# A change to a kernel

A Trainium2 kernel in raw Bass for eight cores. Each change is traced through the code before it is run; then its result is given, and at the end why.

## The inputs

From the reference program:

~~~python
kernel_name = 'mk_macaron_d2_jaxref_r8_d034b1'
~~~

The reference program's inputs, by name, type and shape, before any split over the cores:

~~~text
L0_attn_x: float32 [8, 256, 128]
L0_attn_Wqkv: float32 [384, 128]
L0_attn_Wproj: float32 [128, 128]
L0_attn_bproj: float32 [128]
L0_ffn_norm_g: float32 [128]
L0_ffn_norm_b: float32 [128]
L0_ffn_slot_g: float32 [128]
L0_ffn_slot_b: float32 [128]
L0_ffn_scale: float32 [1]
L0_ffn_slot_embeds: float32 [16, 64, 128]
L0_ffn_Wg: float32 [16, 128, 256]
L0_ffn_bg: float32 [16, 256]
L0_ffn_Wu: float32 [16, 128, 256]
L0_ffn_bu: float32 [16, 256]
L0_ffn_Wd: float32 [16, 256, 128]
L0_ffn_bd: float32 [16, 128]
L1_attn_Wq: float32 [128, 128]
L1_attn_Wk: float32 [128, 128]
L1_attn_Wv: float32 [128, 128]
L1_attn_Wo: float32 [128, 128]
L1_attn_bo: float32 [128]
L1_attn_proj: float32 [16, 32, 8]
L1_ffn_w1_w: float32 [512, 128]
L1_ffn_w1_s: float32 [512]
L1_ffn_w2_w: float32 [512, 128]
L1_ffn_w2_s: float32 [512]
L1_ffn_h1_w: float32 [512, 512]
L1_ffn_h1_s: float32 [512]
L1_ffn_h2_w: float32 [512, 512]
L1_ffn_h2_s: float32 [512]
L1_ffn_w3_w: float32 [128, 512]
L1_ffn_w3_s: float32 [128]
~~~

## The kernel

This version passes the check below. Parts that the changes do not touch are left out, as marked.

~~~python
from contextlib import ExitStack
import concourse.bass as bass
import concourse.mybir as mybir
import numpy as np
ALU = mybir.AluOpType
ACT = mybir.ActivationFunctionType
F32 = mybir.dt.float32
F32R = mybir.dt.float32r
BF16 = mybir.dt.bfloat16
I32 = mybir.dt.int32
U16 = mybir.dt.uint16
AX_X = mybir.AxisListType.X
AX_XY = mybir.AxisListType.XY
P = 128
CORES, SEQ, D = 8, 256, 128
PER = SEQ // P
EXPERTS, SLOTS, FE = 16, 64, 256
NSLOT = EXPERTS * SLOTS
ST = NSLOT // P
# ... lines 20 to 25 left out
HEADS, HD = 16, 8
FEAT = 32
HF = HEADS * FEAT
FG = HF // P
HG = HEADS // FG
QK_BANKS = (0, 1)
X_BANK = {"la": (6, 7), "f0": (0, 1), "fa": (4, 5)}
NORM_BANK = (3, 0)
KEY_ORDER = (1, 0)
PHI_BANK = ((0, 1), (4, 5))
VA = HG * HD + HG
HID = 512
HK = HID // P
# ... lines 39 to 43 left out
ATT_EPS = 1e-6
QK_SCALE = HD ** -0.5
MIXTURE_TILES = 14592
SLOT_BANK = ((2, 6), (3, 7))
DISP_BANK = (4, 5, 6, 4)
SUM_BANK = (7, 5, 7, 5)
ROWS_BY = ("PPAA", "VVAA")
# ... lines 51 to 57 stand in the diff
MOE_TOTALS = dict(
    LN_TOTALS, zt0=1, zt1=1, affine=1, z_full=1, logits=BANKS_L, max_s=BANKS_L, exp=ST, rz=1, disp_turned=BANKS_L,
    disp_a=BANKS_L // 2, disp_b=BANKS_L // 2, slots=BANKS_L, slots_t=BANKS_L, max_part=PER, max_turned=1, negmax_n=1, shifted=BANKS_L,
    comb=BANKS_L, gate_up=ST, biased=ST, gelu=ST // 2, hmid=ST // 2, hturned=ST, hmid_t=ST, down=ST // 2, eout=ST // 2, combined=PER, zcol=PER)
# ... lines 62 to 64 left out
TOTALS = {"m1": MOE_TOTALS, "f1": FFN_TOTALS}
# ... lines 66 to 73 left out
N_EARLY = columns(EARLY, (("ident", P), ("norm_g", 1), ("norm_b", 1), ("slot_g", 1), ("slot_b", 1), ("scale", 1)))
N_LATE = columns(LATE, (("wqkv", 3 * D), ("wproj", D), ("headmask", D), ("bproj", D), ("bo", D), ("fw", 4 * D),
                        ("wqk_rows", 2 * D), ("proj_bd", HF), ("featmask", VA), ("ffn_s", 4 * HK), ("w3_s", D), ("headcols", HEADS)))
def as32(ap):
    return ap.bitcast(F32)
def build(nc, ins, out):
    with ExitStack() as ctx:
        def sb(name, shape, dtype=F32, scope=ctx):
            return scope.enter_context(nc.sbuf_tensor(name, shape, dtype))
        sems = {}
        def sem(name):
            stage, _, what = name.partition("_")
            if stage in ("m0", "m1", "f0", "f1") and what != "x":
                name = f"{stage[0]}_{what}"
            if name not in sems:
                sems[name] = ctx.enter_context(nc.semaphore(name))
            return sems[name]
# ... lines 91 to 93 left out
        def reached(name, value):
            return sem(name), value + earlier(name)
# ... lines 96 to 100 left out
                return self.sem, 1
        first = sb("first", [P, TOKENS + N_EARLY])
        x = first[:, 0:TOKENS].rearrange("p (i d) -> p i d", i=PER)
        early = first[:, TOKENS:]
# ... lines 105 to 110 stand in the diff
        z = {st: sb(f"z_{st}", [P, PER, D]) for st in STAGES}
        bn = {st: sb(f"bn_{st}", [P, PER, 6]) for st in STAGES}
        mom = {st: sb(f"mom_{st}", [P, PER, 2]) for st in STAGES}
        var = {st: sb(f"var_{st}", [P, PER]) for st in STAGES}
        rstd = {st: sb(f"rstd_{st}", [P, PER]) for st in STAGES}
        x_bias = sb("x_bias", [P, 2, PER, D])
        w3_half = sb("w3_half", [P, D])
        den_rows = sb("den_rows", [1, P + D + HEADS])
        qk_feat = sb("qk_feat", [P, 2, HF])
# ... lines 120 to 130 left out
        zt = sb("zt", [P, SEQ], F32, moe)
# ... lines 132 to 134 left out
        disp_t = sb("disp_t", [P, ST, SEQ], F32, moe)
        disp = sb("disp", [P, BANKS_L, PER, 2 * P], F32, moe)
        comb = sb("comb", [P, ST, SEQ], F32, moe)
# ... lines 138 to 140 left out
        max_part = sb("max_part", [P, SEQ], F32, moe)
# ... lines 142 to 144 left out
        hmid_t = sb("hmid_t", [P, ST, FE], F32, moe)
        eout = sb("eout", [P, ST, D + 2], F32, moe)
        zcol = sb("zcol", [P, PER], F32, moe)
# ... lines 148 to 156 stand in the diff
        la_o = sb("la_o", [P, PER, D], F32, la)
# ... lines 158 to 164 stand in the diff
        fa_phi = sb("fa_phi", [P, 4, HF], F32, fav)
        fa_phit = sb("fa_phit", [P, PER, FG, P], F32, fav)
        fa_v = sb("fa_v", [P, PER, FG, VA], F32, fav)
        fa_eps = sb("fa_eps", [P, P], F32, fav)
        fa_kv = sb("fa_kv", [P, FG, VA], F32, fav)
        fa_den = sb("fa_den", [P, PER, HEADS], F32, fav)
        fa_o = sb("fa_o", [P, PER, D], F32, fav)
        fa_ot = sb("fa_ot", [P, SEQ], F32, fav)
        fav.close()
# ... lines 174 to 180 left out
        fz_hi = sb("fz_hi", [P, SEQ], F32R, ffn)
        fz_lo = sb("fz_lo", [P, SEQ], F32R, ffn)
# ... lines 183 to 188 left out
        ps = ctx.enter_context(nc.psum_tensor("ps", [P, 8, 512], F32))
        block = ctx.enter_context(nc.Block())
        def half(i):
            return slice(i * P, i * P + P)
        def lt(name):
            return late[:, LATE[name]]
# ... lines 195 to 202 left out
        SH = ST // 2
# ... lines 204 to 206 left out
        def _(sp):
# ... lines 208 to 214 left out
            sp.dma_start(late[:], ins["late"]).then_inc(sem("ld_late"), 16)
# ... lines 216 to 221 left out
        def _(pool):
            def reciprocal_deviation(st):
                for i in range(PER):
                    pool.wait_ge(*reached(f"{st}_var", i + 1))
                    pool.tensor_tensor(rstd[st][:, i:i + 1], var[st][:, i:i + 1], half_power[:, 0:1], ALU.pow).then_inc(sem(f"{st}_rstd"), 1)
            def affine_rows(st):
# ... lines 228 to 231 left out
                pool.wait_ge(*reached(f"{st}_z", PER))
                pool.tensor_tensor(z_gained[:], z[st][:], gain, ALU.mult).then_inc(sem(f"{st}_affine"), 1)
                pool.wait_ge(*reached(f"{st}_affine", 1))
                pool.tensor_tensor(z_full[:], z_gained[:], bias, ALU.add).then_inc(sem(f"{st}_z_full"), 1)
            def with_bias(st, k, name):
                pool.wait_ge(sem(f"{BEFORE[st]}_x"), PER)
                if k == 0:
                    pool.wait_ge(sem("ld_late"), 16)
# ... lines 240 to 242 left out
            pool.memset(den_rows[:, 0:P], 1.0).then_inc(sem("den_rows"), 1)
            pool.memset(den_rows[:, P:P + D], 0.0).then_inc(sem("den_rows"), 1)
            pool.memset(den_rows[:, P + D:], ATT_EPS).then_inc(sem("den_rows"), 1)
# ... lines 246 to 257 left out
            pool.tensor_tensor(rstd["m0"][:], var["m0"][:], half_power[:, 0:PER], ALU.pow).then_inc(sem("m0_rstd"), PER)
# ... lines 259 to 261 left out
            pool.wait_ge(sem("ld_late"), 16)
# ... lines 263 to 273 left out
            rows = fa_phi[:, 0, :].rearrange("p (h m) -> p h m", m=FEAT)
            pool.tensor_tensor(rows, rows, fa_shift[:, 0, :].unsqueeze(2).broadcast_to([P, HEADS, FEAT]), ALU.subtract).then_inc(sem("fa_subP"), 1)
            reciprocal_deviation("f1")
        @block.tensor
        def _(pe):
            def turn(dst, src):
                return pe.transpose(dst, src, ident)
# ... lines 281 to 289 left out
            def turn_tokens(st, banks):
                for i in range(PER):
                    pe.wait_ge(*reached(f"{st}_z", i + 1))
                    turn(ps[:, banks[i], 0:P], z[st][:, i, :])\
                        .then_inc(sem(f"{st}_zturned"), 1)
            def turn_slot_rows(h):
                for j in range(SH):
                    who = ROWS_BY[h][j]
                    pe.wait_ge(sem(f"slot_norm{who}{h}"), ROWS_BY[h][:j + 1].count(who))
                    mm = turn(ps[:, SLOT_BANK[h][j // 2], half(j % 2)], slot_rows[:, h * SH + j, :])
                    if j % 2:
                        mm.then_inc(sem("slot_turned"), 1)
            def moe_tensor(st):
# ... lines 303 to 317 left out
                for k in range(BANKS_L):
# ... lines 319 to 322 left out
                    if st == "m1" and k < 2:
                        pe.wait_ge(sem("qk_feat"), k + 1)
                    for h in range(2):
                        t = 2 * k + h
                        mm = pe.matmul(ps[:, k, h * SEQ:h * SEQ + SEQ], slot_t[:, half(t)], zt[:],
                                       start=h == 0, stop=False, skip_group_check=True)
                    mm.then_inc(sem(f"{st}_logits"), 1)
                def dispatch_ready(k):
                    pe.wait_ge(*reached(f"{st}_disp_b" if k < 2 else f"{st}_disp_a", k % 2 + 1))
                def turn_dispatch(k):
# ... lines 333 to 335 left out
                    for i in range(PER):
                        for h in range(2):
                            mm = turn(ps[:, DISP_BANK[k], i * SEQ + h * P:i * SEQ + h * P + P], disp_t[:, 2 * k + h, half(i)])
                    mm.then_inc(sem(f"{st}_disp_turned"), 1)
                def slots(k):
# ... lines 341 to 345 left out
                    for i in range(PER):
                        mm = pe.matmul(ps[:, SUM_BANK[k], 0:2 * P], z_full[:, i, :], disp[:, k, i, :], start=i == 0, stop=i == PER - 1)
                    mm.then_inc(sem(f"{st}_slots"), 1)
# ... lines 349 to 356 left out
                for i in range(PER):
                    mm = turn(ps[:, 6, half(i)], max_part[:, half(i)])
                mm.then_inc(sem(f"{st}_max_turned"), 1)
                slots(3)
                def shift():
# ... lines 362 to 364 left out
                    for k in range(BANKS_L):
                        for i in range(PER):
                            mm = pe.matmul(ps[:, k, :].rearrange("p (h i n) -> p i h n", h=2, i=PER)[:, i],
# ... lines 368 to 370 left out
                        mm.then_inc(sem(f"{st}_shifted"), 1)
                def gate_and_up(t):
# ... lines 373 to 378 left out
                    for e in range(2):
                        mm = pe.matmul(ps[e * SLOTS:e * SLOTS + SLOTS, 4 + t % HALF_T, :], slots_t[:, t * P + e * SLOTS:t * P + e * SLOTS + SLOTS],
                                       w_up[:, t, e * 2 * FE:e * 2 * FE + 2 * FE], start=True, stop=True)
                    mm.then_inc(sem(f"{st}_gate_up"), 1)
                def turn_hidden(t):
# ... lines 384 to 388 left out
                    for f in range(2):
                        mm = turn(ps[:, t % HALF_T, half(f)], hmid[:, t, half(f)])
                    mm.then_inc(sem(f"{st}_hturned"), 1)
                def down(t):
# ... lines 393 to 402 left out
                    for f in range(2):
                        for e in range(2):
                            rows = slice(e * SLOTS, e * SLOTS + SLOTS)
                            at = e * 2 * D + f * D
                            mm = pe.matmul(ps[rows, bank, half(t % 2)], hmid_t[:, t, f * P + e * SLOTS:f * P + e * SLOTS + SLOTS],
                                           w_down[:, t, at:at + D], start=f == 0, stop=f == 1, skip_group_check=True)
                    if t % 2:
                        mm.then_inc(sem(f"{st}_down"), 1)
                def combine(t, i):
                    pe.wait_ge(*reached(f"{st}_eout", t // 2 + 1))
                    mm = pe.matmul(ps[:, 6 + i, 0:D + 1], comb[:, t, half(i)], eout[:, t, 0:D + 1], start=t == 0, stop=t == ST - 1)
                    if t == ST - 1:
                        mm.then_inc(sem(f"{st}_combined"), 1)
# ... lines 416 to 420 left out
                    turn_hidden(t)
                for t in range(HALF_T):
                    down(t)
# ... lines 424 to 430 stand in the diff
                for t in range(HALF_T, ST):
                    down(t)
                for pair in ((4, 5), (6, 7)):
                    for i in range(PER):
                        for t in pair:
                            combine(t, i)
# ... lines 437 to 462 stand in the diff
                features_of(0)
                pe.wait_ge(sem(f"{st}_qfeat"), 1)
                pe.wait_ge(sem(f"{st}_kv"), 2)
                for i in range(PER):
                    pe.matmul(ps[:, 4 + i, 0:D + HEADS], la_feat[:, 1, half(i)], la_kv[:], start=False, stop=True, skip_group_check=True)\
                        .then_inc(sem(f"{st}_sums"), 1)
                keep_clock(1, WARM["la_sums"])
# ... lines 470 to 472 left out
                for i in range(PER):
                    pe.wait_ge(sem(f"{st}_o"), i + 1)
                    turn(ps[:, 2 + i, 0:P], la_o[:, i, :]).then_inc(sem(f"{st}_oturned"), 1)
                for i in range(PER):
                    pe.wait_ge(sem(f"{st}_ot"), i + 1)
                    pe.matmul(ps[:, X_BANK[st][i], 0:D], la_ot[:, half(i)], lt("wproj"), start=False, stop=True, skip_group_check=True)\
                        .then_inc(sem(f"{st}_projected"), 1)
                features_of(1)
                keep_clock(2, WARM[st])
            def ffn_tensor(st):
                def network(exact):
# ... lines 484 to 494 left out
                    for layer in range(2):
                        def product(k, part, o):
                            at = (W12, H1)[layer] + k * HID + o * P
                            return pe.matmul(ps[:, 4 * layer + o, 0:SEQ], w[:, at:at + P], view(part[:, layer, k, :]),
                                             start=k == 0 and part is act_hi, stop=k == HK - 1 and part is act_lo, skip_group_check=True)
                        first = ((0, "hi"), (0, "lo"), (1, "hi")) if layer == 0 else ((0, "hi"), (1, "hi"), (0, "lo"))
                        for k, name in first + ((1, "lo"), (2, "hi"), (2, "lo")):
# ... lines 502 to 506 left out
                            if st == "f0" and layer == 1 and name == "hi" and k in (1, 2):
                                pe.wait_ge(*reached(f"{st}_whole1", k))
                                residual(st, k - 1, x[:, k - 1, :])
                        pe.wait_ge(*reached(f"{st}_hi{layer}", HK))
                        pe.wait_ge(*reached(f"{st}_lo{layer}", HK))
                        for o in range(HK):
# ... lines 513 to 518 stand in the diff
                with pe.If(any_low != 0):
                    network(False)
# ... lines 521 to 527 stand in the diff
                        mm = pe.matmul(ps[:, i, 0:D], act_whole[:, 2, k, half(i)], ffw[:, H2 + k * D:H2 + k * D + D],
                                       start=k == 0 and st == "f1", stop=k == HK - 1, skip_group_check=True)
                        if k == HK - 1:
                            mm.then_inc(sem(f"{st}_last"), 1)
                if st != "f1":
                    keep_clock(2, WARM[st])
# ... lines 534 to 542 stand in the diff
                        for r in range(2):
                            at = i * P + r * 64
# ... lines 545 to 565 stand in the diff
                    pe.matmul(ps[:, 2, 0:FG * VA], fa_eps[:], va[:, i, :], start=i == 0, stop=False, skip_group_check=True)
                for n, i in enumerate(KEY_ORDER):
                    pe.wait_ge(sem(f"{st}_exp"), n + 1)
                    for g in range(FG):
                        for r in range(2):
                            at = g * P + r * 64
                            mm = pe.matmul(ps[r * 64:r * 64 + 64, 2, g * VA:g * VA + VA], fa_phi[:, i, at:at + 64],
                                           fa_v[:, i, g, :], start=False, stop=n == PER - 1, skip_group_check=True)
                mm.then_inc(sem(f"{st}_kv_sums"), 1)
                for i in range(PER):
                    pe.wait_ge(sem(f"{st}_exp"), PER + i + 1)
                    for g in range(FG):
                        mm = turn(ps[:, PHI_BANK[i][g // 2], half(g % 2)], fa_phi[:, PER + i, half(g)])
                        if g % 2:
                            mm.then_inc(sem(f"{st}_phi_turned"), 1)
                pe.wait_ge(sem(f"{st}_kv"), 1)
                for i in range(PER):
                    for side in range(2):
                        pe.wait_ge(sem(f"{st}_phit{side}"), i + 1)
                    for g in range(FG):
                        for r in range(2):
                            mm = pe.matmul(ps[r * 64:r * 64 + 64, 6 + i, g * VA:g * VA + VA], fa_phit[:, i, g, r * 64:r * 64 + 64], fa_kv[:, g, :],
                                           start=True, stop=True)
                    mm.then_inc(sem(f"{st}_sums"), 1)
# ... lines 590 to 593 left out
                for i in range(PER):
                    pe.wait_ge(sem(f"{st}_o"), i + 1)
                    turn(ps[:, i, 0:P], fa_o[:, i, :]).then_inc(sem(f"{st}_oturned"), 1)
                for i in range(PER):
                    pe.wait_ge(sem(f"{st}_ot"), i + 1)
                    pe.matmul(ps[:, X_BANK[st][i], 0:D], fa_ot[:, half(i)], fw[:, 3 * D:4 * D], start=False, stop=True, skip_group_check=True)\
                        .then_inc(sem(f"{st}_projected"), 1)
# ... lines 601 to 604 left out
        def _(act):
# ... lines 606 to 611 left out
            def keep_rows(st, i):
                before = BEFORE[st]
                act.wait_ge(*reached(f"{st}_z", i + 1))
                act.copy(x[:, i, :], ps[:, X_BANK[before][i], 0:D]).then_inc(sem(f"{before}_x"), 1)
            def moe_scalar(st):
# ... lines 617 to 622 left out
                def dispatch(k):
                    act.wait_ge(*reached(f"{st}_disp_turned", k + 1))
                    act.copy(disp[:, k].rearrange("p i n -> p (i n)"), ps[:, DISP_BANK[k], :]).then_inc(sem(f"{st}_disp_a"), 1)
                def slots_out(k):
                    act.wait_ge(*reached(f"{st}_slots", k + 1))
                    act.copy(slots_t[:, 2 * k * P:2 * k * P + 2 * P], ps[:, SUM_BANK[k], 0:2 * P]).then_inc(sem(f"{st}_slots_t"), 1)
                def combine_weights(k):
                    act.wait_ge(*reached(f"{st}_shifted", k + 1))
                    act.activation(comb[:, 2 * k:2 * k + 2, :].rearrange("p t n -> p (t n)"), ps[:, k, :], ACT.Exp).then_inc(sem(f"{st}_comb"), 1)
                if st == "m0":
# ... lines 633 to 635 left out
                    act.copy(ident_r[:], ident).then_inc(sem("ident_r"), 1)
# ... lines 637 to 641 left out
                def slots_turned_out(h):
                    act.wait_ge(sem("slot_turned"), 2 * h + 1)
                    act.activation(slot_t[:, h * 512:h * 512 + 2 * P], ps[:, SLOT_BANK[h][0], 0:2 * P], ACT.Identity,
                                   bias=slot_col[:, 1:2], scale=slot_col[:, 0:1]).then_inc(sem("slot_tA"), 1)
                def tokens_out(i):
                    act.wait_ge(*reached(f"{st}_zturned", i + 1))
                    act.activation(zt[:, half(i)], ps[:, 4 + i, 0:P], ACT.Identity, bias=early_col("norm_b"), scale=early_col("norm_g"))\
                        .then_inc(sem(f"{st}_zt{i}"), 1)
# ... lines 650 to 677 left out
                def hidden_out(t):
                    act.wait_ge(*reached(f"{st}_hturned", t + 1))
                    act.copy(hmid_t[:, t, :], ps[:, t % HALF_T, 0:FE]).then_inc(sem(f"{st}_hmid_t"), 1)
                gelu(0)
                gelu(2)
                if st == "m1":
# ... lines 684 to 689 left out
                if st == "m1":
# ... lines 691 to 693 left out
                if st == "m1":
                    for u in range(2, CHECKS):
                        low_halves(u)
                if st == "m1":
                    act.preload_act_table(ACT.Silu)
# ... lines 699 to 714 stand in the diff
                features_of(0)
                for i in range(PER):
                    act.wait_ge(sem(f"{st}_oturned"), i + 1)
# ... lines 718 to 723 stand in the diff
                    act.wait_ge(*reached(f"{st}_zturned", i + 1))
                    act.copy(fz_hi[:, half(i)], ps[:, 6 + i, 0:P]).then_inc(sem(f"{st}_zhi"), 1)
                scales = lt("ffn_s")
                def silu(o):
                    act.wait_ge(*reached(f"{st}_gate", o + 1))
                    act.activation(silu_out[:, o, :], ps[:, o, 0:SEQ], ACT.Silu, scale=scales[:, o:o + 1]).then_inc(sem(f"{st}_silu"), 1)
                def rounded(o):
                    act.wait_ge(*reached(f"{st}_mixed", o + 1))
                    act.copy(act_hi[:, 0, o, :], act_whole[:, 0, o, :]).then_inc(sem(f"{st}_hi0"), 1)
# ... lines 733 to 738 left out
                act.preload_act_table(ACT.Gelu)
                for layer in range(2):
                    for o in range(HK):
                        act.wait_ge(*reached(f"{st}_hidden{layer}", o + 1))
                        scale = scales[:, (2 + layer) * HK + o:(2 + layer) * HK + o + 1]
                        if layer == 0:
# ... lines 745 to 763 stand in the diff
                        act.wait_ge(*((sem(f"{st}_subP"), 1) if a == 0 else (sem(f"{st}_sub"), a)))
                        act.activation(fa_phi[:, a, :], fa_phi[:, a, :], ACT.Exp, scale=rstd[st][:, a % PER:a % PER + 1]).then_inc(sem(f"{st}_exp"), 1)
                for i in range(PER):
                    act.wait_ge(sem(f"{st}_rstd"), i + 1)
                act.wait_ge(sem(f"{st}_vrows"), 1)
                for i in range(PER):
                    act.mul(fa_v[:, i, :, 0:HG * HD], ps[:, 1, half(i)].rearrange("p (g d) -> p g d", g=FG), rstd[st][:, i:i + 1])\
                        .then_inc(sem(f"{st}_v"), 1)
                exponentials(KEY_ORDER)
                exponentials(range(PER, 2 * PER))
                for i in range(PER):
                    act.wait_ge(sem(f"{st}_phi_turned"), 2 * i + 1)
                    act.activation(fa_phit[:, i, 0:FG // 2].rearrange("p g n -> p (g n)"), ps[:, PHI_BANK[i][0], 0:2 * P], ACT.Identity, bias=fa_eps[:, 0:1])\
                        .then_inc(sem(f"{st}_phit0"), 1)
                act.preload_act_table(ACT.Silu)
                for i in range(PER):
                    act.wait_ge(sem(f"{st}_oturned"), i + 1)
                    act.copy(fa_ot[:, half(i)], ps[:, i, 0:P]).then_inc(sem(f"{st}_ot"), 1)
            for st in STAGES:
                {"m": moe_scalar, "l": linear_attention_scalar, "f": ffn_scalar}[st[0]](st) if st != "fa" else favor_scalar(st)
            act.wait_ge(sem("f1_x"), PER)
            act.dma_start(out.rearrange("(t p) d -> p t d", p=P)[:, 1, :], x[:, 1, :]).then_inc(sem("stored"), 16)
        @block.vector
        def _(dve):
            def rows_ready(st, i):
                before = BEFORE[st]
                if before not in X_BANK:
                    return sem(f"{before}_x"), i + 1
                return reached(f"{before}_last", i + 1) if before == "f0" else (sem(f"{before}_projected"), i + 1)
            def rows_of_x(st, i):
                before = BEFORE[st]
                return ps[:, X_BANK[before][i], 0:D] if before in X_BANK else x[:, i, :]
            def normalise(st):
                go = Steps(f"{st}_moments")
                a, b = (1.0 + LN_EPS, LN_EPS * LN_EPS) if st[0] == "m" else (1.0, LN_EPS)
                for i in range(PER):
                    dve.wait_ge(*(rows_ready(st, i)))
                    dve.bn_stats(bn[st][:, i, :], rows_of_x(st, i)).then_inc(*go.step())
# ... lines 802 to 812 stand in the diff
            def first_moments():
                go = Steps("m0_moments")
                dve.wait_ge(sem("ld_first"), 16)
                for i in range(PER):
                    dve.bn_stats(bn["m0"][:, i, :], x[:, i, :]).then_inc(*go.step())
                for i in range(PER):
                    dve.wait_ge(go.sem, i + 1)
                    dve.bn_aggr(mom["m0"][:, i, :], bn["m0"][:, i, :]).then_inc(*go.step())
                dve.wait_ge(go.sem, go.n)
                dve.tensor_scalar(var["m0"][:], mom["m0"][:, :, 1], 1.0 + LN_EPS, LN_EPS * LN_EPS, ALU.mult, ALU.add).then_inc(sem("m0_var"), PER)
# ... lines 823 to 826 left out
            def slot_moments(h):
# ... lines 828 to 832 left out
                dve.tensor_scalar(slot_r[:, 0, cut], slot_stat[:, cut, 1], LN_EPS, None, ALU.add).then_inc(sem("slot_var"), 1)
            def slots_turned_out(h):
                dve.wait_ge(sem("slot_turned"), 2 * h + 2)
                dve.wait_ge(sem("slot_col"), 2)
                dve.tensor_scalar(slot_t[:, h * 512 + 2 * P:h * 512 + 512], ps[:, SLOT_BANK[h][1], 0:2 * P], slot_col[:, 0:1], slot_col[:, 1:2],
                                  ALU.mult, ALU.add).then_inc(sem("slot_tV"), 1)
            def token_out(st, i):
                dve.wait_ge(*reached(f"{st}_zturned", i + 1))
                dve.tensor_scalar(zt[:, half(i)], ps[:, 4 + i, 0:P], early_col("norm_g"), early_col("norm_b"), ALU.mult, ALU.add)\
                    .then_inc(sem(f"{st}_zt{i}"), 1)
# ... lines 843 to 856 left out
            def slot_columns():
                dve.wait_ge(sem("ld_first"), 16)
                for k, name in enumerate(("slot_g", "slot_b")):
                    dve.tensor_tensor(slot_col[:, k:k + 1], early_col(name), early_col("scale"), ALU.mult).then_inc(sem("slot_col"), 1)
            def moe_vector(st):
                if st == "m0":
# ... lines 863 to 869 left out
                    scaled(st)
# ... lines 871 to 873 left out
                    slot_shift(1)
                    slot_norms(1)
                    logit_maximum(st, 0)
# ... lines 877 to 883 stand in the diff
                    token_out(st, 1)
                    for k in range(BANKS_L):
                        logit_maximum(st, k)
# ... lines 887 to 890 left out
                for i in range(PER):
                    dve.tensor_reduce(max_part[:, half(i)], ps[:, 0:BANKS_L, :].rearrange("p k (h i n) -> p i n k h", h=2, i=PER)[:, i],
# ... lines 893 to 895 left out
                dve.tensor_reduce(negmax_n[:], ps[:, 6, 0:SEQ].rearrange("p (i s) -> p i s", i=PER), AX_X, ALU.max, negate=True)\
# ... lines 897 to 903 left out
                def mix(t):
                    dve.wait_ge(*reached(f"{st}_gelu", t // 2 + 1))
                    at = t % HALF_T
                    dve.tensor_tensor(hmid[:, t:t + 2, :], gate_up_of(t, 2, slice(FE, 2 * FE)), gate[:, at:at + 2, :], ALU.mult).then_inc(sem(f"{st}_hmid"), 1)
                def experts_out(t):
                    dve.wait_ge(*reached(f"{st}_down", t // 2 + 1))
                    dve.tensor_tensor(eout[:, t:t + 2, 0:D], ps[:, 4 + t // 2 % 2, 0:2 * D].rearrange("p (t d) -> p t d", t=2),
                                      w_down[:, t:t + 2, DOWN_BIAS:], ALU.add).then_inc(sem(f"{st}_eout"), 1)
# ... lines 912 to 921 left out
                if st == "m1":
# ... lines 923 to 926 left out
                if st == "m1":
# ... lines 928 to 931 left out
                if st == "m1":
                    dve.wait_ge(sem("la_x"), PER)
                for i in range(PER):
                    dve.wait_ge(*reached(f"{st}_combined", i + 1))
                    dve.reciprocal(zcol[:, i:i + 1], ps[:, 6 + i, D:D + 1]).then_inc(sem(f"{st}_zcol"), 1)
# ... lines 937 to 961 stand in the diff
                for i in range(PER):
                    dve.wait_ge(sem(f"{st}_divide"), i + 1)
                    dve.tensor_tensor(la_o[:, i, :].rearrange("p (h d) -> p h d", d=HD), ps[:, 4 + i, 0:D].rearrange("p (h d) -> p h d", d=HD),
                                      la_den[:, i, :].unsqueeze(2).broadcast_to([P, HEADS, HD]), ALU.mult).then_inc(sem(f"{st}_o"), 1)
            def ffn_vector(st):
                def low(layer, o, ready):
                    dve.wait_ge(*reached(f"{st}_hi{layer}", o + 1))
                    dve.wait_ge(*reached(f"{st}_{ready}", o + 1))
                    dve.tensor_tensor(act_lo[:, layer, o, :], act_whole[:, layer, o, :], as32(act_hi[:, layer, o, :]), ALU.subtract)\
                        .then_inc(sem(f"{st}_lo{layer}"), 1)
                normalise(st)
                scaled(st)
                for i in range(PER):
                    dve.wait_ge(*reached(f"{st}_zhi", i + 1))
                    dve.tensor_tensor(fz_lo[:, half(i)], ps[:, 6 + i, 0:P], as32(fz_hi[:, half(i)]), ALU.subtract).then_inc(sem(f"{st}_zlo"), 1)
                scales = lt("ffn_s")
                for o in range(HK):
                    dve.wait_ge(*reached(f"{st}_up", o + 1))
                    dve.wait_ge(*reached(f"{st}_silu", o + 1))
                    dve.scalar_tensor_tensor(act_whole[:, 0, o, :], ps[:, 4 + o, 0:SEQ], scales[:, HK + o:HK + o + 1], silu_out[:, o, :],
                                             ALU.mult, ALU.mult).then_inc(sem(f"{st}_mixed"), 1)
                    if o >= 1:
                        low(0, o - 1, "mixed")
# ... lines 985 to 992 stand in the diff
                    low(1, o, "whole1")
                if st == "f1":
                    dve.wait_ge(sem("fa_x"), PER)
                for i in range(PER if st == "f1" else 0):
                    dve.wait_ge(*reached(f"{st}_last", i + 1))
                    dve.tensor_tensor(x[:, i, :], ps[:, i, 0:D], x[:, i, :], ALU.add).then_inc(sem(f"{st}_x"), 1)
            def favor_vector(st):
                def by_head(ap):
                    return ap.rearrange("p (h m) -> p h m", m=FEAT)
                def maximum(a):
                    dve.wait_ge(sem(f"{st}_xw"), a + 1)
                    dve.tensor_reduce(fa_max[:, a, :], by_head(ps[:, 4 + a, :]), AX_X, ALU.max).then_inc(sem(f"{st}_max"), 1)
                def shift(a):
# ... lines 1006 to 1008 left out
                    dve.wait_ge(sem(f"{st}_rstd"), i + 1)
                    dve.scalar_tensor_tensor(fa_shift[:, a, :], ps[:, NORM_BANK[a // PER], i * HEADS:i * HEADS + HEADS], rstd[st][:, i:i + 1],
                                             fa_max[:, a, :], ALU.mult, ALU.add).then_inc(sem(f"{st}_shift"), 1)
                def subtract(a):
                    dve.wait_ge(sem(f"{st}_shift"), a + 1)
# ... lines 1014 to 1021 stand in the diff
                shift(1)
                subtract(1)
                for step in (maximum, shift, subtract):
# ... lines 1025 to 1027 left out
                dve.tensor_tensor(fa_kv[:], ps[:, 2, 0:FG * VA].rearrange("p (g v) -> p g v", g=FG), lt("featmask").unsqueeze(1).broadcast_to([P, FG, VA]),
                                  ALU.mult).then_inc(sem(f"{st}_kv"), 1)
# ... lines 1030 to 1032 left out
                for i in range(PER):
                    dve.wait_ge(sem(f"{st}_phi_turned"), 2 * i + 2)
                    dve.tensor_scalar(fa_phit[:, i, FG // 2:].rearrange("p g n -> p (g n)"), ps[:, PHI_BANK[i][1], 0:2 * P], ATT_EPS, None, ALU.add)\
                        .then_inc(sem(f"{st}_phit1"), 1)
                for i in range(PER):
                    dve.wait_ge(sem(f"{st}_sums"), i + 1)
                    dve.tensor_scalar(den[i], sums[i][:, :, HG * HD:], ATT_EPS * FEAT, None, ALU.add).then_inc(*go.step())
# ... lines 1040 to 1042 left out
                    dve.tensor_tensor(fa_o[:, i, :].rearrange("p (g h d) -> p g h d", g=FG, h=HG),
                                      sums[i][:, :, 0:HG * HD].rearrange("p g (h d) -> p g h d", h=HG),
                                      den[i].unsqueeze(3).broadcast_to([P, FG, HG, HD]), ALU.mult).then_inc(sem(f"{st}_o"), 1)
            for st in STAGES:
                {"m": moe_vector, "l": linear_attention_vector, "f": ffn_vector}[st[0]](st) if st != "fa" else favor_vector(st)
def arrange(a):
# ... lines 1049 to 1052 left out
    rows = lambda m, k: np.ascontiguousarray(m.reshape(k, P, -1).transpose(1, 0, 2).reshape(P, -1))
# ... lines 1054 to 1084 left out
def kernel(**inputs):
# ... lines 1086 to 1091 left out
    tokens = a["L0_attn_x"].reshape(CORES, PER, P, D).transpose(0, 2, 1, 3).reshape(CORES, P, TOKENS)
# ... lines 1093 to 1098 left out
~~~

## The check

Each version is built for the chip and then run in the instruction-level simulator with its race detector on. The run must end, and the outputs must be finite and agree with the reference within bounds. A version can fail by a data race, a semaphore race, a deadlock, NaN or inf, wrong values, a read of memory that it has not written, or a refusal by the build. The simulator fills memory that was never written with NaN and refuses most reads of bytes that still belong to an earlier tile. The race detector takes semaphore waits and drains, with what follows from them, as order. Queue order serves between TensorE's matmuls and transposes, except in the row-tile case below; on another engine it does not order a compute instruction's write after an earlier compute instruction's read, whatever the distance. It also counts as data races, when nothing orders them, two engines on one PSUM bank and 32-partition quadrant, reads included; two matmuls from different row tiles of one tiling mode into one bank and quadrant; and two Pool instructions in which different Q7 cores both read or both write the same 16 partitions, the cores being counted from each operand's start partition. A wait on an engine's compute instruction covers its earlier compute instructions. Most reads of SBUF or PSUM bytes last written under another tensor's name are refused, padding included.

## Change 1, to the kernel above

~~~diff
--- before.py
+++ after.py
@@ -51,7 +51,7 @@
 TOKENS = PER * D
 CHECKS = 4
 HALF_T = ST // 2
-WARM = {"start": 4, "tokens": 4, "rows": 2, "slots": 2, "m0": 3, "la_sums": 2, "la": 4, "m1": 3, "f0": 4, "fa_sums": 2, "fa": 9}
+WARM = {"start": 4, "tokens": 4, "rows": 2, "slots": 2, "m0": 0, "la_sums": 2, "la": 4, "m1": 2, "f0": 1, "fa_sums": 2, "fa": 9}
 STAGES = ("m0", "la", "m1", "f0", "fa", "f1")
 BEFORE = dict(zip(STAGES, ("ld",) + STAGES[:-1]))
 LN_TOTALS = dict(moments=2 * PER, var=PER, rstd=PER, z=PER, zturned=PER)
@@ -105,6 +105,7 @@
         late = sb("late", [P, N_LATE])
         ident = early[:, EARLY["ident"]]
         ident_r = sb("ident_r", [P, P], F32R)
+        centre = sb("centre", [P, P])
         norm_rows = sb("norm_rows", [P, 2 * D])
         half_power = sb("half_power", [P, ST // 2])
         zeros = sb("zeros", [P, 512])
@@ -148,9 +149,10 @@
         moe.close()
         la = ExitStack()
         la_zt = sb("la_zt", [P, SEQ], F32, la)
+        la_xt = sb("la_xt", [P, SEQ], F32, la)
         la_v = sb("la_v", [P, PER, D + 2], F32, la)
         la_exp = sb("la_exp", [P, 2, SEQ], F32, la)
-        la_min = sb("la_min", [P, 2, SEQ], F32, la)
+        la_relu = sb("la_relu", [P, 2, SEQ], F32, la)
         la_feat = sb("la_feat", [P, 2, SEQ], F32, la)
         la_kv = sb("la_kv", [P, D + HEADS], F32, la)
         la_den = sb("la_den", [P, PER, HEADS], F32, la)
@@ -158,7 +160,7 @@
         la_ot = sb("la_ot", [P, SEQ], F32, la)
         la.close()
         fav = ExitStack()
-        fa_zt = sb("fa_zt", [P, SEQ], F32, fav)
+        fa_xt = sb("fa_xt", [P, SEQ], F32, fav)
         fa_sq = sb("fa_sq", [P, 2, SEQ], F32, fav)
         fa_max = sb("fa_max", [P, 4, HEADS], F32, fav)
         fa_shift = sb("fa_shift", [P, 4, HEADS], F32, fav)
@@ -424,7 +426,7 @@
                 for t in range(HALF_T, ST):
                     turn_hidden(t)
                 if st == "m0":
-                    pe.wait_ge(sem("twos"), 1)
+                    pe.wait_ge(sem("filled"), 1)
                 for t in range(HALF_T):
                     for i in range(PER):
                         combine(t, i)
@@ -437,26 +439,35 @@
                     if st == "m1" and pair[0] == 4:
                         pe.wait_ge(sem("inexact_max"), 1)
                         turn(ps[0:1, 4, 0:P], inexact_max[:, 0:1]).then_inc(sem("inexact_turned"), 1)
+                if st == "m0":
+                    pe.wait_ge(sem("ld_late"), 16)
+                    pe.wait_ge(sem("filled"), 2)
+                    pe.matmul(ps[:, 1, 0:2 * D], centre[:], lt("wqkv")[:, D:3 * D], start=True, stop=True).then_inc(sem("centred"), 1)
+                else:
+                    pe.matmul(ps[:, 3, 0:3 * D], centre[:], lt("fw")[:, 0:3 * D], start=True, stop=True).then_inc(sem("centred"), 1)
                 keep_clock_long(2, WARM[st])
             def linear_attention_tensor(st):
                 def features_of(k):
                     pe.matmul(ps[:, QK_BANKS[k], :], lt("wqk_rows")[:, k * D:k * D + D], lt("proj_bd"), start=True, stop=True).then_inc(sem("qk_feat_ps"), 1)
+                wqkv, fw = lt("wqkv"), lt("fw")
+                for i in range(PER):
+                    pe.wait_ge(sem("m0_x"), i + 1)
+                    turn(ps[:, 4 + i, 0:P], x[:, i, :]).then_inc(sem(f"{st}_xturned"), 1)
+                for k in range(2):
+                    mm = pe.matmul(ps[:, 6, half(k)], fw[:, k * D:k * D + D], centre[:], start=True, stop=True)
+                mm.then_inc(sem("centred"), 1)
+                for i in range(PER):
+                    pe.wait_ge(sem(f"{st}_xt"), i + 1)
+                    pe.matmul(ps[:, 2 + i, 0:2 * D], la_xt[:, half(i)], wqkv[:, D:3 * D], start=True, stop=True).then_inc(sem(f"{st}_keys"), 1)
+                pe.wait_ge(sem("den_rows"), 3)
+                for i in range(PER):
+                    pe.matmul(ps[:, 4 + i, 0:D + HEADS], den_rows[:, 0:P], den_rows[:, P:], start=True, stop=False, skip_group_check=True)
                 turn_tokens(st, (0, 7))
-                pe.wait_ge(sem("ld_late"), 16)
-                wqkv = lt("wqkv")
-                for i in range(PER):
-                    pe.wait_ge(sem(f"{st}_zt"), i + 1)
-                    pe.matmul(ps[:, 2 + i, 0:D], la_zt[:, half(i)], wqkv[:, D:2 * D], start=True, stop=True).then_inc(sem(f"{st}_keys"), 1)
+                pe.wait_ge(sem(f"{st}_zt"), PER)
                 pe.matmul(ps[:, 1, 0:SEQ], wqkv[:, 0:D], la_zt[:], start=True, stop=True).then_inc(sem(f"{st}_queries"), 1)
-                for i in range(PER):
-                    mm = pe.matmul(ps[:, 7, half(i)], la_zt[:, half(i)], wqkv[:, 2 * D:3 * D], start=True, stop=True)
-                mm.then_inc(sem(f"{st}_values"), 1)
-                pe.wait_ge(sem("den_rows"), 3)
-                for i in range(PER):
-                    pe.matmul(ps[:, 4 + i, 0:D + HEADS], den_rows[:, 0:P], den_rows[:, P:], start=True, stop=False, skip_group_check=True)
-                pe.wait_ge(sem(f"{st}_v"), 1)
-                pe.wait_ge(sem("la_ones"), 1)
-                for i in range(PER):
+                pe.wait_ge(sem("filled"), 3)
+                for i in range(PER):
+                    pe.wait_ge(sem(f"{st}_v"), i + 1)
                     pe.wait_ge(sem(f"{st}_kfeat"), i + 1)
                     mm = pe.matmul(ps[:, 6, 0:D + 1], la_feat[:, 0, half(i)], la_v[:, i, 0:D + 1], start=i == 0, stop=i == PER - 1)
                 mm.then_inc(sem(f"{st}_kv_sums"), 1)
@@ -513,6 +524,7 @@
                             product(HK - 1, act_hi, o)
                             product(HK - 1, act_lo, o).then_inc(sem(f"{st}_hidden{layer}"), 1)
                 if st == "f0":
+                    pe.wait_ge(sem("weights"), 3)
                     pe.wait_ge(sem("inexact"), 1)
                     pe.wait_ge(sem("ffw_hi"), 16)
                 any_low = pe.value_load(inexact[:], min_val=0, max_val=1)
@@ -521,7 +533,7 @@
                 with pe.If(any_low == 0):
                     network(True)
                 if st == "f0":
-                    pe.wait_ge(sem("w3_scaled"), 1)
+                    pe.wait_ge(sem("w3_scaled"), 2)
                 for k in range(HK):
                     pe.wait_ge(*reached(f"{st}_whole2", k + 1))
                     for i in range(PER):
@@ -534,9 +546,9 @@
             def favor_tensor(st):
                 fw = lt("fw")
                 def transposed(k):
-                    pe.matmul(ps[:, 0, 0:SEQ], fw[:, k * D:k * D + D], fa_zt[:], start=True, stop=True).then_inc(sem(f"{st}_qk"), 1)
+                    pe.matmul(ps[:, 0, 0:SEQ], fw[:, k * D:k * D + D], fa_xt[:], start=True, stop=True).then_inc(sem(f"{st}_qk"), 1)
                 def features(a):
-                    pe.matmul(ps[:, 4 + a, :], fa_zt[:, half(a % 2)], qk_feat[:, a // 2, :], start=True, stop=True).then_inc(sem(f"{st}_xw"), 1)
+                    pe.matmul(ps[:, 4 + a, :], fa_xt[:, half(a % 2)], qk_feat[:, a // 2, :], start=True, stop=True).then_inc(sem(f"{st}_xw"), 1)
                 def norms(k):
                     pe.wait_ge(sem(f"{st}_sq"), k + 1)
                     for i in range(PER):
@@ -545,21 +557,24 @@
                             mm = pe.matmul(ps[r * 64:r * 64 + 64, NORM_BANK[k], i * HEADS:i * HEADS + HEADS], fa_sq[:, k, at:at + 64],
                                            lt("headcols"), start=True, stop=True)
                     mm.then_inc(sem(f"{st}_norms"), 1)
-                turn_tokens(st, (6, 7))
-                pe.wait_ge(sem(f"{st}_zt"), 1)
+                for i in range(PER):
+                    pe.wait_ge(sem("f0_x"), i + 1)
+                    turn(ps[:, 6 + i, 0:P], x[:, i, :]).then_inc(sem(f"{st}_xturned"), 1)
+                pe.wait_ge(sem(f"{st}_xt"), 1)
                 features(0)
-                pe.wait_ge(sem(f"{st}_zt"), PER)
+                pe.wait_ge(sem(f"{st}_xt"), PER)
+                pe.wait_ge(*reached(f"{st}_var", PER))
                 transposed(0)
                 features(1)
                 norms(0)
                 features(2)
                 transposed(1)
                 for i in range(PER):
-                    mm = pe.matmul(ps[:, 1, half(i)], fa_zt[:, half(i)], fw[:, 2 * D:3 * D], start=True, stop=True)
+                    mm = pe.matmul(ps[:, 1, half(i)], fa_xt[:, half(i)], fw[:, 2 * D:3 * D], start=True, stop=True)
                 mm.then_inc(sem(f"{st}_vrows"), 1)
                 features(3)
                 norms(1)
-                pe.wait_ge(sem("fa_const"), 2)
+                pe.wait_ge(sem("filled"), 5)
                 pe.wait_ge(sem(f"{st}_v"), PER)
                 va = fa_v[:].rearrange("p i g v -> p i (g v)")
                 for i in range(PER):
@@ -699,16 +714,31 @@
                 else:
                     act.preload_act_table(ACT.Exp)
             def linear_attention_scalar(st):
-                for i in range(PER):
+                def key_exponentials(i):
+                    act.wait_ge(sem(f"{st}_keys"), i + 1)
+                    act.wait_ge(sem(f"{st}_rstd"), i + 1)
+                    act.activation(la_exp[:, 0, half(i)], ps[:, 2 + i, 0:D], ACT.Exp, scale=rstd[st][:, i:i + 1]).then_inc(sem(f"{st}_kexp"), 1)
+                def values(i):
+                    act.mul(la_v[:, i, 0:D], ps[:, 2 + i, D:2 * D], rstd[st][:, i:i + 1]).then_inc(sem(f"{st}_v"), 1)
+                def turned_out(i):
                     act.wait_ge(sem(f"{st}_zturned"), i + 1)
                     act.copy(la_zt[:, half(i)], ps[:, 7 * i, 0:P]).then_inc(sem(f"{st}_zt"), 1)
-                for i in range(PER):
-                    act.wait_ge(sem(f"{st}_keys"), i + 1)
-                    act.activation(la_exp[:, 0, half(i)], ps[:, 2 + i, 0:D], ACT.Exp).then_inc(sem(f"{st}_kexp"), 1)
+                act.wait_ge(sem("centred"), 1)
+                act.copy(lt("wqkv")[:, D:3 * D], ps[:, 1, 0:2 * D]).then_inc(sem("weights"), 1)
+                for i in range(PER):
+                    act.wait_ge(sem(f"{st}_xturned"), i + 1)
+                    act.copy(la_xt[:, half(i)], ps[:, 4 + i, 0:P]).then_inc(sem(f"{st}_xt"), 1)
+                act.wait_ge(sem("centred"), 2)
+                act.copy(lt("wqk_rows"), ps[:, 6, 0:2 * D]).then_inc(sem("weights"), 1)
+                key_exponentials(0)
+                values(0)
+                turned_out(0)
+                key_exponentials(1)
+                turned_out(1)
+                values(1)
                 act.wait_ge(sem(f"{st}_queries"), 1)
                 act.activation(la_exp[:, 1, :], ps[:, 1, 0:SEQ], ACT.Exp).then_inc(sem(f"{st}_qexp"), 1)
-                act.wait_ge(sem(f"{st}_values"), 1)
-                act.copy(la_v[:, :, 0:D], ps[:, 7, 0:SEQ].rearrange("p (i c) -> p i c", i=PER)).then_inc(sem(f"{st}_v"), 1)
+                act.activation(la_relu[:, 1, :], ps[:, 1, 0:SEQ], ACT.Relu).then_inc(sem(f"{st}_qrelu"), 1)
                 def features_of(k):
                     act.wait_ge(sem("qk_feat_ps"), k + 1)
                     act.mul(qk_feat[:, k, :], ps[:, QK_BANKS[k], :], QK_SCALE).then_inc(sem("qk_feat"), 1)
@@ -718,6 +748,9 @@
                     act.copy(la_ot[:, half(i)], ps[:, 2 + i, 0:P]).then_inc(sem(f"{st}_ot"), 1)
                 features_of(1)
             def ffn_scalar(st):
+                if st == "f0":
+                    act.wait_ge(sem("centred"), 3)
+                    act.copy(lt("fw")[:, 0:3 * D], ps[:, 3, 0:3 * D]).then_inc(sem("weights"), 1)
                 for i in range(PER):
                     if st == "f1":
                         keep_rows(st, i)
@@ -745,19 +778,20 @@
                             act.activation(act_hi[:, 1, o, :], ps[:, o, 0:SEQ], ACT.Gelu, scale=scale).then_inc(sem(f"{st}_hi1"), 1)
                         act.activation(act_whole[:, layer + 1, o, :], ps[:, 4 * layer + o, 0:SEQ], ACT.Gelu, scale=scale)\
                             .then_inc(sem(f"{st}_whole{layer + 1}"), 1)
-                if st == "f0":
-                    act.preload_act_table(ACT.Exp)
             def favor_scalar(st):
                 for i in range(PER):
-                    keep_rows(st, i)
-                    act.wait_ge(sem(f"{st}_zturned"), i + 1)
-                    act.copy(fa_zt[:, half(i)], ps[:, 6 + i, 0:P]).then_inc(sem(f"{st}_zt"), 1)
+                    act.wait_ge(*reached("f0_last", i + 1))
+                    act.copy(x[:, i, :], ps[:, X_BANK["f0"][i], 0:D]).then_inc(sem("f0_x"), 1)
+                for i in range(PER):
+                    act.wait_ge(sem(f"{st}_xturned"), i + 1)
+                    act.copy(fa_xt[:, half(i)], ps[:, 6 + i, 0:P]).then_inc(sem(f"{st}_xt"), 1)
                 def squares(k):
                     act.wait_ge(sem(f"{st}_qk"), k + 1)
                     act.activation(fa_sq[:, k, :], ps[:, 0, 0:SEQ], ACT.Square, scale=QK_SCALE * 0.5 ** 0.5).then_inc(sem(f"{st}_sq"), 1)
                 squares(0)
                 act.wait_ge(sem(f"{st}_max"), 1)
                 act.copy(fa_phi[:, 0, :], ps[:, 4, :]).then_inc(sem(f"{st}_copied"), 1)
+                act.preload_act_table(ACT.Exp)
                 squares(1)
                 def exponentials(tiles):
                     for a in tiles:
@@ -802,11 +836,9 @@
                     dve.wait_ge(go.sem, go.n)
                     dve.bn_aggr(mom[st][:, i, :], bn[st][:, i, :]).then_inc(*go.step())
                     dve.wait_ge(go.sem, go.n)
-                    if st == "fa":
-                        dve.tensor_scalar(z[st][:, i, :], rows_of_x(st, i), mom[st][:, i, 0:1], None, ALU.subtract).then_inc(sem(f"{st}_z"), 1)
                     dve.tensor_scalar(var[st][:, i:i + 1], mom[st][:, i, 1:2], a, b, ALU.mult, ALU.add).then_inc(sem(f"{st}_var"), 1)
-            def scaled(st):
-                for i in range(PER):
+            def scaled(st, *tiles):
+                for i in tiles or range(PER):
                     dve.wait_ge(*reached(f"{st}_rstd", i + 1))
                     dve.tensor_scalar(z[st][:, i, :], rows_of_x(st, i), mom[st][:, i, 0:1], rstd[st][:, i:i + 1], ALU.subtract, ALU.mult)\
                         .then_inc(sem(f"{st}_z"), 1)
@@ -877,7 +909,8 @@
                     slots_turned_out(1)
                     for k in range(1, BANKS_L):
                         logit_maximum(st, k)
-                    dve.memset(eout[:, :, D:D + 2], 2.0).then_inc(sem("twos"), 1)
+                    dve.memset(eout[:, :, D:D + 2], 2.0).then_inc(sem("filled"), 1)
+                    dve.tensor_scalar(centre[:], ident, 1.0 / D, None, ALU.subtract).then_inc(sem("filled"), 1)
                 else:
                     normalise(st)
                     scaled(st)
@@ -937,25 +970,30 @@
                     dve.wait_ge(*reached(f"{st}_zcol", i + 1))
                     dve.scalar_tensor_tensor(x[:, i, :], ps[:, 6 + i, 0:D], zcol[:, i:i + 1], x[:, i, :], ALU.mult, ALU.add).then_inc(sem(f"{st}_x"), 1)
             def linear_attention_vector(st):
+                def positive_keys(i):
+                    dve.wait_ge(sem(f"{st}_keys"), i + 1)
+                    dve.tensor_scalar(la_relu[:, 0, half(i)], ps[:, 2 + i, 0:D], rstd[st][:, i:i + 1], 0.0, ALU.mult, ALU.max)\
+                        .then_inc(sem(f"{st}_krelu"), 1)
                 def key_features(i):
                     dve.wait_ge(sem(f"{st}_kexp"), i + 1)
-                    dve.tensor_scalar(la_min[:, 0, half(i)], la_exp[:, 0, half(i)], 1.0, None, ALU.min).then_inc(sem(f"{st}_kmin"), 1)
-                    dve.wait_ge(sem(f"{st}_kmin"), i + 1)
-                    dve.scalar_tensor_tensor(la_feat[:, 0, half(i)], ps[:, 2 + i, 0:D], 0.0, la_min[:, 0, half(i)], ALU.max, ALU.add)\
+                    dve.wait_ge(sem(f"{st}_krelu"), i + 1)
+                    dve.scalar_tensor_tensor(la_feat[:, 0, half(i)], la_exp[:, 0, half(i)], 1.0, la_relu[:, 0, half(i)], ALU.min, ALU.add)\
                         .then_inc(sem(f"{st}_kfeat"), 1)
                 normalise(st)
-                scaled(st)
-                dve.memset(la_v[:, :, D:D + 2], 1.0).then_inc(sem("la_ones"), 1)
-                for i in range(PER):
-                    key_features(i)
-                dve.wait_ge(sem(f"{st}_qexp"), 1)
-                dve.tensor_scalar(la_min[:, 1, :], la_exp[:, 1, :], 1.0, None, ALU.min).then_inc(sem(f"{st}_qmin"), 1)
-                dve.wait_ge(sem(f"{st}_qmin"), 1)
-                dve.scalar_tensor_tensor(la_feat[:, 1, :], ps[:, 1, 0:SEQ], 0.0, la_min[:, 1, :], ALU.max, ALU.add).then_inc(sem(f"{st}_qfeat"), 1)
+                scaled(st, 0)
+                positive_keys(0)
+                scaled(st, 1)
+                dve.memset(la_v[:, :, D:D + 2], 1.0).then_inc(sem("filled"), 1)
+                key_features(0)
+                positive_keys(1)
+                key_features(1)
                 dve.wait_ge(sem("ld_late"), 16)
                 dve.wait_ge(sem(f"{st}_kv_sums"), 1)
                 dve.tensor_scalar(la_kv[:, D:D + HEADS], lt("headcols"), ps[:, 6, D:D + 1], None, ALU.mult).then_inc(sem(f"{st}_kv"), 1)
                 dve.tensor_tensor(la_kv[:, 0:D], ps[:, 6, 0:D], lt("headmask"), ALU.mult).then_inc(sem(f"{st}_kv"), 1)
+                dve.wait_ge(sem(f"{st}_qexp"), 1)
+                dve.wait_ge(sem(f"{st}_qrelu"), 1)
+                dve.scalar_tensor_tensor(la_feat[:, 1, :], la_exp[:, 1, :], 1.0, la_relu[:, 1, :], ALU.min, ALU.add).then_inc(sem(f"{st}_qfeat"), 1)
                 for i in range(PER):
                     dve.wait_ge(sem(f"{st}_sums"), i + 1)
                     dve.reciprocal(la_den[:, i, :], ps[:, 4 + i, D:D + HEADS]).then_inc(sem(f"{st}_divide"), 1)
@@ -985,8 +1023,8 @@
                 low(0, HK - 1, "mixed")
                 if st == "f0":
                     w3 = ffw[:, H2:].rearrange("p (k d) -> p k d", k=HK)
-                    dve.tensor_scalar(w3_half[:], lt("w3_s"), 0.5, None, ALU.mult).then_inc(sem("w3_half"), 1)
-                    dve.wait_ge(sem("w3_half"), 1)
+                    dve.tensor_scalar(w3_half[:], lt("w3_s"), 0.5, None, ALU.mult).then_inc(sem("w3_scaled"), 1)
+                    dve.wait_ge(sem("w3_scaled"), 1)
                     dve.wait_ge(sem("ld_ffw"), 16)
                     dve.tensor_tensor(w3, w3, w3_half[:].unsqueeze(1).broadcast_to([P, HK, D]), ALU.mult).then_inc(sem("w3_scaled"), 1)
                 for o in range(HK):
@@ -1014,8 +1052,8 @@
                     dve.tensor_tensor(by_head(fa_phi[:, a, :]), by_head(ps[:, 4 + a, :]),
                                       fa_shift[:, a, :].unsqueeze(2).broadcast_to([P, HEADS, FEAT]), ALU.subtract).then_inc(sem(f"{st}_sub"), 1)
                 normalise(st)
-                dve.memset(fa_v[:, :, :, HG * HD:], 1.0).then_inc(sem("fa_const"), 1)
-                dve.memset(fa_eps[:], ATT_EPS).then_inc(sem("fa_const"), 1)
+                dve.memset(fa_v[:, :, :, HG * HD:], 1.0).then_inc(sem("filled"), 1)
+                dve.memset(fa_eps[:], ATT_EPS).then_inc(sem("filled"), 1)
                 maximum(0)
                 maximum(1)
                 shift(0)
~~~

### Trace

1. The hunks, in order.
   - `WARM`: m0 goes to 0, m1 to 2, f0 to 1.
   - New `centre` [128,128].
   - `la_xt` is added, `la_min` becomes `la_relu`, `fa_zt` becomes `fa_xt`.
   - PE, MoE: `twos` becomes `filled`. New matmuls write bank 1 (m0) and bank 3 (m1) and increment `centred`.
   - PE, linear attention: x is transposed into banks 4 and 5, weight rows go to bank 6, keys and values share banks 2 and 3, and the queries wait is rearranged.
   - PE, FFN: waits `weights` 3 and `w3_scaled` 2.
   - PE, favor: x is transposed into banks 6 and 7, with waits on `fa_xt`, `fa_var` and `filled` 5.
   - ACT: copies of the centred weights, scaled key exponentials, values, query Relu; in favor, an earlier copy of x and a moved table preload.
   - DVE: `centre`, `positive_keys`, reordered features, `filled` and `w3_scaled` counts, and no z for fa.

2. Does `filled` mean one thing at each wait? DVE increments it for the `eout` memset (1), `centre` (2), the `la_v` ones (3), the `fa_v` ones (4) and `fa_eps` (5). All five come from one engine in that order, and PE waits for 1, 2, 3 and 5. `w3_scaled` rises to 1 on `w3_half` and to 2 on the product, and PE waits for 2. Both counts agree.

3. Is `centre` legal and written first? `dve.tensor_scalar(centre[:], ident, 1.0 / D, None, ALU.subtract)` has one SBUF input and gives I - 1/128. The m0 matmul waits `ld_late` 16 and `filled` 2. The matrix is symmetric, so `centre.T @ W` removes the column mean over d. For the rows, `fw_k.T @ centre` gives out[c,d'] with the mean over d removed. The values hold.

4. Is bank 1 free for the first `centred`? Its last tenants are the turned hidden tiles t=1 and 5, copied out by ACT's `hidden_out`. `down` consumes `hmid_t`, and its own waits are in left-out lines, as in the unchanged part. The combine of the last pair follows `eout` 4, which follows every `down`. No new access lies ahead of that chain. Bank 3 in m1 has the same tenants, t=3 and 7.

5. The weight write-backs. ACT waits `centred` 1, reads bank 1 and writes `wqkv[:, D:3D]`, then copies the `la_xt` tiles. PE's key matmul waits `la_xt` i+1, whose increment comes from a later ACT instruction, so it covers the weight write. For `wqk_rows`, ACT waits `centred` 2. `features_of(0)` has no wait of its own, but PE has met `la_v` 2 in the kv_sums loop, and `values(1)` follows that copy on ACT. For `fw`, ACT waits `centred` 3 and PE waits `weights` 3 before the favor reads. PE's earlier reads of `fw` come before that `centred` 3 matmul. Closed by these waits.

6. PSUM reuse in linear attention. Banks 4 and 5: `den_rows` overwrites them after PE has met `la_xt` 2, so ACT's reads are done. Bank 6: the row matmul follows `m0_x` 2, so DVE has read the combined sums, and kv_sums follows `la_v` 2. Bank 7: `turn_tokens` i=1 also follows `m0_x` 2. Bank 1: queries wait `la_zt` 2, behind ACT's read of that bank.

7. Can the new order deadlock? PE gives xturned 1 and 2, `centred` 2, keys 1 and 2, then transposes z as DVE supplies it. ACT runs exp 0, value 0, turned 0 (needs z 1), exp 1, turned 1 (needs z 2), value 1. DVE runs `scaled` 0, positive 0, `scaled` 1, the memset, features 0 (needs kexp 1), positive 1, features 1 (kexp 2). Each wait is fed by something earlier that does not depend on it, so there is no cycle.

8. Who reads bank 2 after keys 1? On ACT: `act.wait_ge(sem(f"{st}_keys"), i + 1)`, then `rstd`, then `act.activation(la_exp[:, 0, half(i)], ps[:, 2 + i, 0:D], ACT.Exp, ...)`, followed by `act.mul(la_v..., ps[:, 2 + i, D:2 * D], ...)`. On DVE, `positive_keys(0)` waits only `la_keys` 1, and by queue order stands behind `scaled(0)`, which needs rstd 1. It then reads `ps[:, 2 + i, 0:D]`. Could something make one side wait for the other? DVE's wait on `kexp` 1 stands in `key_features(0)`, after `positive_keys(0)`. `krelu` is awaited only by DVE itself. ACT's next wait is zturned 1, fed by z 1 from before the positive step. So bank 2, all four quadrants, is read by ACT and DVE with no order between them. The old form put DVE's bank read behind `kexp`, when ACT's read was done.

9. The same question for i=1, bank 3. `positive_keys(1)` follows kexp 1 but waits for nothing from ACT's exp 1, and ACT's exp 1 and value 1 do not wait for krelu. These are unordered as well. The PSUM page of the Trainium skill says that ScalarE read with VectorE read on one bank and quadrant raises `PSUM_COLLISION`, disjoint columns included. That also catches value 0 in columns 128 to 255 against DVE in columns 0 to 127.

10. Favor. Formerly `keep_rows` waited for `fa_z` i+1, behind DVE's reads. Now ACT waits only `reached("f0_last", i + 1)` and copies `ps[:, X_BANK["f0"][i], 0:D]`, bank i. DVE's `rows_ready("fa", i)` returns the same `f0_last` count, and `bn_stats` reads the same bank. After `f0_last` 1 both may read bank 0 at once, and bank 1 likewise after 2. The added wait on `fa_var` PER orders only PE's later write to bank 0. This is a second pair of the same kind.

11. Remaining places. The query features now read `la_exp` and `la_relu` in SBUF behind qexp and qrelu, so bank 1 has ACT alone. The fa x transposes wait `f0_x`, written by ACT. `fa_xt` is written before `features` reads it. What `keep_clock_long` does with a count of 0 is in left-out lines.

12. Weighing. Weight centring, counts and the wait graph hold together. The faults are unordered ACT and DVE reads of one PSUM bank, met first in `la` on banks 2 and 3 and again in `fa` on banks 0 and 1. No semaphore orders them on any schedule, and the check counts reads. The forecast is a data race through a PSUM bank conflict.

Verdict before the run: it fails with a data race (chance of passing: 5 in 100).

### Result

The version failed with a data race.

~~~text
PsumBankConflict: PSUM bank conflict (core 0): Activation READ(ps) and the earlier DVE READ(ps) both use PSUM bank 2, partitions 0-31, and nothing orders them: the earlier instruction is DVE instruction #75 and engine Activation is only synchronized with DVE instructions through #70.
Prior Instruction I-1696 : DVE TensorScalarPtr wait:S[la_keys]>=1 out=[dt.float32@la_relu_set:[[512, 128], [1, 128]]] in=[dt.float32@ps_set+1024:[[4096, 128], [1, 128]], dt.float32@rstd_la_set:[[2, 128], [1, 1]], 0] op0=AluOpType.mult reverse0=False op1=AluOpType.max reverse1=False apply_transpose=False is_tensor_scalar_addr=False is_scalar_tensor_tensor=False is_tensor_tensor_scan=False negate_second_output=False  update:S[la_krelu]++1
Current Instruction I-1334 : ACT Activation wait:S[la_rstd]>=1 out=[dt.float32@la_exp_set:[[512, 128], [1, 128]]] in=[dt.float32@ps_set+1024:[[4096, 128], [1, 128]], 0, dt.float32@rstd_la_set:[[2, 128], [1, 1]], 0] func=ActivationFunctionType.Exp  update:S[la_kexp]++1
~~~

## Trying a fix

Steps 8 and 9 found this fault: ACT #I-1334 (`la_kexp`) and DVE #I-1696 (`la_krelu`) read bank 2, ordered only by `la_keys` and `la_rstd`. Waiting for `la_v` i + 1 also covers ACT's value read. Step 10's pair on banks 0 and 1 is mended by reading `x` after `f0_x`.

~~~diff
--- before.py
+++ after.py
@@ -822,10 +822,10 @@
             def rows_ready(st, i):
                 before = BEFORE[st]
-                if before not in X_BANK:
+                if before not in ("la", "fa"):
                     return sem(f"{before}_x"), i + 1
-                return reached(f"{before}_last", i + 1) if before == "f0" else (sem(f"{before}_projected"), i + 1)
+                return sem(f"{before}_projected"), i + 1
             def rows_of_x(st, i):
                 before = BEFORE[st]
-                return ps[:, X_BANK[before][i], 0:D] if before in X_BANK else x[:, i, :]
+                return ps[:, X_BANK[before][i], 0:D] if before in ("la", "fa") else x[:, i, :]
             def normalise(st):
                 go = Steps(f"{st}_moments")
@@ -972,5 +972,5 @@
             def linear_attention_vector(st):
                 def positive_keys(i):
-                    dve.wait_ge(sem(f"{st}_keys"), i + 1)
+                    dve.wait_ge(sem(f"{st}_v"), i + 1)
                     dve.tensor_scalar(la_relu[:, 0, half(i)], ps[:, 2 + i, 0:D], rstd[st][:, i:i + 1], 0.0, ALU.mult, ALU.max)\
                         .then_inc(sem(f"{st}_krelu"), 1)
~~~

Each `la_v` count follows both ACT reads of its bank, so DVE reads alone. No cycle arises: value 0 needs nothing from `positive_keys(0)`, and value 1 needs z 2, issued before `positive_keys(1)`. In `fa`, DVE leaves banks 0 and 1 to ACT and reads the same fp32 rows from `x`; ACT's copies do not wait for DVE's moments. The remaining risk is a fault hidden behind the first one, likely in left-out lines such as the clock helpers. Chance of passing: 82 in 100.

The patched version passed the check.

The run confirms the patch as a whole; the patched version was not run on a chip, and no run tested the `fa` hunks alone. It cures the fault. It gives up DVE's overlap with ACT's exponential and value, and `scaled(st, 1)` now also stands behind value 0. "DVE leaves banks 0 and 1 to ACT" holds for the `f0` rows only: `shift` later reads bank 0. PE's `fa_var` wait is no longer needed to keep its writes to banks 0 and 1 behind DVE's row reads.

## Why change 1 failed

The deciding rule is the check's: two engines on one PSUM bank and quadrant conflict, reads included, unless semaphore waits or drains order them. Before the change `key_features` waited for ACT's exponential before DVE read the bank, and in favor `keep_rows` waited for `fa_z`, behind DVE's reads.

A chip can show this fault too: the Trainium skill's PSUM page measured ScalarE read with VectorE read on one bank and quadrant as `PSUM_COLLISION`, with wrong data, when they overlap.

The trace in hindsight. The forecast was right. Step 8 decided it, and the message names its pair.

Step 5 holds but leaves out that the `centred` 3 matmul itself reads `lt("fw")[:, 0:3 * D]`, the very columns ACT overwrites; the order holds because ACT waits for that matmul's own increment.

Step 6 is wrong that kv_sums follows `la_v` 2: its first matmul into bank 6 waits only for `la_v` 1. That is enough here, since `values(0)` follows ACT's copy out of that bank. Step 10's "only PE's later write to bank 0" is too narrow: the same wait also stands before PE's value rows in bank 1.

Steps 9 and 10 named further pairs, in bank 3 and in banks 0 and 1 for favor. The failing run stopped at bank 2, so it did not show them; the patched version has neither. Step 11 left `keep_clock_long` with a count of 0 open; PE passes that call before the keys of `la`, which the failing run reached, and the patched version passed with the count still 0. Step 4 rested partly on left-out lines.

To carry over. When a wait is dropped or a step is split so that VectorE and ScalarE both read one PSUM bank and quadrant, check that each pair of reads, other columns of the bank included, is still ordered by a semaphore wait or a drain, directly or through what follows from one.
